# Reordering of the per-batch schedule on PE, ScalarE, VectorE and GpSimd: next-batch transposes, layernorm steps and first-layer matmuls interleaved more finely with the current batch's attention and FFN work

A Trainium2 kernel in raw Bass, reviewed for correctness before it was run.

## The reference

~~~python
import numpy as np
import jax
import jax.numpy as jnp
def _softmax(x, axis=-1):
    return jax.nn.softmax(x, axis=axis)
def _gelu(x):
    return jax.nn.gelu(x, approximate=True)
def _silu(x):
    return jax.nn.silu(x)
def _sigmoid(x):
    return jax.nn.sigmoid(x)
def _layernorm(x, axis=-1, eps=1e-05):
    m = jnp.mean(x, axis=axis, keepdims=True)
    v = jnp.var(x, axis=axis, keepdims=True)
    return (x - m) / jnp.sqrt(v + eps)
def _scatter_add(tgt, idx, src, axis=0):
    return tgt.at[idx].add(src)
def _segment_sum(src, seg, n):
    return jax.ops.segment_sum(src, seg, n)
kernel_name = 'mk_sandwich_d1_jaxref_r2_2f6a4d'
def setup_inputs(seed: int=0):
    np.random.seed(seed)
    _w = jnp.asarray
    def _L0_attn_setup():
        import jax, jax.numpy as jnp
        import numpy as np
        D_MODEL = 512
        D_STATE = 128
        key = jax.random.key(seed)
        ks = jax.random.split(key, 16)
        dm, ds = (D_MODEL, D_STATE)
        def lin(kw, kb, out_f, in_f):
            bound = 1.0 / np.sqrt(in_f)
            W = jax.random.uniform(kw, (out_f, in_f), jnp.float32, -bound, bound)
            b = jax.random.uniform(kb, (out_f,), jnp.float32, -bound, bound)
            return (W, b)
        x = jax.random.normal(ks[0], (8, 1024, dm), jnp.float32)
        A = jax.random.normal(ks[1], (ds, ds), jnp.float32) * 0.05
        B_w, B_b = lin(ks[2], ks[3], ds, dm)
        C_w, C_b = lin(ks[4], ks[5], dm, ds)
        D_w, D_b = lin(ks[6], ks[7], dm, dm)
        s_w1, s_b1 = lin(ks[8], ks[9], dm // 2, dm)
        s_w2, s_b2 = lin(ks[10], ks[11], ds, dm // 2)
        g_w, g_b = lin(ks[12], ks[13], dm, dm)
        return {'x': x, 'A': A, 'B_w': B_w, 'B_b': B_b, 'C_w': C_w, 'C_b': C_b, 'D_w': D_w, 'D_b': D_b, 's_w1': s_w1, 's_b1': s_b1, 's_w2': s_w2, 's_b2': s_b2, 'g_w': g_w, 'g_b': g_b}
    _L0_attn_in = _L0_attn_setup()
    def _L0_ffn_setup():
        import jax, jax.numpy as jnp
        import numpy as np
        D_MODEL = 512
        EXPERT_DIM = 256
        N_EXPERTS = 8
        TOP_K = 2
        def _sq_relu(h):
            return jnp.square(jax.nn.relu(h))
        key = jax.random.key(seed)
        ks = jax.random.split(key, 6)
        s = 0.02
        x = jax.random.normal(ks[0], (2, 1024, D_MODEL), dtype=jnp.float32)
        Ws1 = jax.random.normal(ks[1], (D_MODEL, EXPERT_DIM), dtype=jnp.float32) * s
        Ws2 = jax.random.normal(ks[2], (EXPERT_DIM, D_MODEL), dtype=jnp.float32) * s
        W1 = jax.random.normal(ks[3], (N_EXPERTS, D_MODEL, EXPERT_DIM), dtype=jnp.float32) * s
        W2 = jax.random.normal(ks[4], (N_EXPERTS, EXPERT_DIM, D_MODEL), dtype=jnp.float32) * s
        Wr = jax.random.normal(ks[5], (D_MODEL, N_EXPERTS), dtype=jnp.float32) * s
        return {'x': x, 'Ws1': Ws1, 'Ws2': Ws2, 'W1': W1, 'W2': W2, 'Wr': Wr}
    _L0_ffn_in = _L0_ffn_setup()
    _d = {'L0_attn_x': _L0_attn_in['x'], 'L0_attn_A': _L0_attn_in['A'], 'L0_attn_B_w': _L0_attn_in['B_w'], 'L0_attn_B_b': _L0_attn_in['B_b'], 'L0_attn_C_w': _L0_attn_in['C_w'], 'L0_attn_C_b': _L0_attn_in['C_b'], 'L0_attn_D_w': _L0_attn_in['D_w'], 'L0_attn_D_b': _L0_attn_in['D_b'], 'L0_attn_s_w1': _L0_attn_in['s_w1'], 'L0_attn_s_b1': _L0_attn_in['s_b1'], 'L0_attn_s_w2': _L0_attn_in['s_w2'], 'L0_attn_s_b2': _L0_attn_in['s_b2'], 'L0_attn_g_w': _L0_attn_in['g_w'], 'L0_attn_g_b': _L0_attn_in['g_b'], 'L0_ffn_Ws1': _L0_ffn_in['Ws1'], 'L0_ffn_Ws2': _L0_ffn_in['Ws2'], 'L0_ffn_W1': _L0_ffn_in['W1'], 'L0_ffn_W2': _L0_ffn_in['W2'], 'L0_ffn_Wr': _L0_ffn_in['Wr']}
    _x0 = _d['L0_attn_x']
    _d['L0_attn_x'] = jax.random.normal(jax.random.fold_in(jax.random.key(seed), 1), (8, 1024, 512), dtype=_x0.dtype)
    del _x0
    return _d
def reference(L0_attn_x, L0_attn_A, L0_attn_B_w, L0_attn_B_b, L0_attn_C_w, L0_attn_C_b, L0_attn_D_w, L0_attn_D_b, L0_attn_s_w1, L0_attn_s_b1, L0_attn_s_w2, L0_attn_s_b2, L0_attn_g_w, L0_attn_g_b, L0_ffn_Ws1, L0_ffn_Ws2, L0_ffn_W1, L0_ffn_W2, L0_ffn_Wr):
    def _L0_attn_ref(x, A, B_w, B_b, C_w, C_b, D_w, D_b, s_w1, s_b1, s_w2, s_b2, g_w, g_b):
        import jax, jax.numpy as jnp
        import numpy as np
        D_MODEL = 512
        D_STATE = 128
        s = jax.nn.sigmoid(jax.nn.silu(jnp.einsum('btd,hd->bth', x, s_w1) + s_b1) @ s_w2.T + s_b2)
        Bt = jnp.einsum('btd,sd->bts', x, B_w) + B_b
        u = Bt * s
        h0 = jnp.zeros((x.shape[0], A.shape[0]), x.dtype)
        def step(h, u_t):
            h = h @ A.T + u_t
            return (h, h)
        _, hs = jax.lax.scan(step, h0, jnp.swapaxes(u, 0, 1))
        hs = jnp.swapaxes(hs, 0, 1)
        y = jnp.einsum('bts,ds->btd', hs, C_w) + C_b + jnp.einsum('btd,ed->bte', x, D_w) + D_b
        gate = jax.nn.sigmoid(jnp.einsum('btd,ed->bte', x, g_w) + g_b)
        return y * gate
    def _L0_ffn_ref(x, Ws1, Ws2, W1, W2, Wr):
        import jax, jax.numpy as jnp
        import numpy as np
        D_MODEL = 512
        EXPERT_DIM = 256
        N_EXPERTS = 8
        TOP_K = 2
        def _sq_relu(h):
            return jnp.square(jax.nn.relu(h))
        shape = x.shape
        xf = x.reshape(-1, D_MODEL)
        out_shared = _sq_relu(xf @ Ws1) @ Ws2
        logits = xf @ Wr
        top_vals, top_idx = jax.lax.top_k(logits, TOP_K)
        rw = jax.nn.softmax(top_vals.astype(jnp.float32), axis=-1).astype(x.dtype)
        onehot = jax.nn.one_hot(top_idx, N_EXPERTS, dtype=x.dtype)
        prob = jnp.einsum('tk,tke->te', rw, onehot)
        prob = jnp.trunc(prob)
        h = _sq_relu(jnp.einsum('td,edf->tef', xf, W1))
        y = jnp.einsum('tef,efd->ted', h, W2)
        out_routed = jnp.einsum('ted,te->td', y, prob)
        return (out_shared + out_routed).reshape(shape)
    x = L0_attn_x
    x = x + _layernorm(_L0_attn_ref(_layernorm(x, axis=-1), L0_attn_A, L0_attn_B_w, L0_attn_B_b, L0_attn_C_w, L0_attn_C_b, L0_attn_D_w, L0_attn_D_b, L0_attn_s_w1, L0_attn_s_b1, L0_attn_s_w2, L0_attn_s_b2, L0_attn_g_w, L0_attn_g_b), axis=-1)
    x = x + _layernorm(_L0_ffn_ref(_layernorm(x, axis=-1), L0_ffn_Ws1, L0_ffn_Ws2, L0_ffn_W1, L0_ffn_W2, L0_ffn_Wr), axis=-1)
    return x
_drawn_inputs = setup_inputs
def setup_inputs(seed=0):
    import zlib
    import numpy as np
    out = dict(_drawn_inputs(seed))
    spreads = {}
    factors = {'L0_attn_B_b': 5.509, 'L0_attn_s_b1': 55.607, 'L0_attn_s_b2': 8.0, 'L0_attn_g_b': 6.637}
    for name, (base, spread) in spreads.items():
        noise = np.random.default_rng([zlib.crc32(name.encode()), seed]).standard_normal(out[name].shape)
        drawn = base * np.exp(spread * noise) if base else spread * noise
        out[name] = jnp.asarray(drawn.astype(out[name].dtype))
    for name, factor in factors.items():
        out[name] = (out[name] * factor).astype(out[name].dtype)
    return out
~~~

## The kernel before

This version passed the check below.

Parts that the change does not touch are left out, as marked.

~~~python
from contextlib import ExitStack
import concourse.bass as bass
from concourse import mybir
ALU = mybir.AluOpType
ACT = mybir.ActivationFunctionType
AX = mybir.AxisListType
F32 = mybir.dt.float32
F32R = mybir.dt.float32r
I32 = mybir.dt.int32
P = 128
EPS = 1e-5
def build(nc, x, A, AT, BwT, Bb, CwT, Cb, DwT, Db, s1T, s1b, s2T, s2b, gwT, gb, Ws1, Ws2, W1, W2, Wr, eye, out):
    NB, T, D = x.shape
    NS = A.shape[0]
    NE, _, FH = W1.shape
    KD = D // P
    KF = FH // P
    L = T // P
    MS = 4
    NM = L // MS
    assert NS == P and D == 512 and FH == 256 and L == 8 and T == P * L
    x_v = x.rearrange("b (c j) d -> b c j d", j=L)
    out_v = out.rearrange("b (c j) d -> b c j d", j=L)
    x1_dram = nc.dram_tensor("x1_scratch", [NB, T, D], F32).ap()
    x1_v = x1_dram.rearrange("b (c j) d -> b c j d", j=L)
    with ExitStack() as ctx:
        def sb(name, shape, dt=F32):
            return ctx.enter_context(nc.sbuf_tensor(name, shape, dt))
        def sem(name):
            return ctx.enter_context(nc.semaphore(name))
# ... lines 31 to 39 left out
        RC = 2 * NE
# ... lines 41 to 62 left out
        POW = [1, 2, 3, 4, 5, 6, 7, 8, 16, 24, 32, 64, 96, 128, 256, 384, 512]
# ... lines 64 to 84 left out
        TR = [ctx.enter_context(nc.psum_tensor(f"TR{i}", [P, 512], F32)) for i in range(2)]
        TM = [ctx.enter_context(nc.psum_tensor(f"TM{i}", [P, 512], F32)) for i in range(3)]
        FM = [ctx.enter_context(nc.psum_tensor(f"FM{i}", [P, 512], F32)) for i in range(2)]
        SC = ctx.enter_context(nc.psum_tensor("SC", [P, 512], F32))
        BODY = dict(g_done=L, scan_done=12, y_done=L, t_done=L, w1_done=NM * KF, r_done=NM, rt_done=NM, w2_done=L,
# ... lines 90 to 94 left out
        PREP = dict(ft_done=L, h_done=NM * KF, b_done=NM, s_done=NM,
# ... lines 96 to 98 left out
        S = {n: sem(n) for n in (*BODY, *PREP)}
# ... lines 100 to 112 left out
        EDGE = {n: sem("routed_" + n) for n in (
            "x_in", "o_ok", "o_st", "w_in0", "w_in1", "w_free", "ws_in", "var", "rs", "xn", "tr", "xt", "lg", "d", "e",
            "pr", "h", "hr", "hr1", "y", "acc")}
        def body_at(name, b, i=0):
            k = BODY[name]
            return b * k + (k if k == 16 else i + 1)
        def prep_at(name, n, i=0):
            k = PREP[name]
            return n * k + (k if k == 16 else i + 1)
# ... lines 122 to 134 left out
        PA = u_f[:, 384:512]
        PP = [sg[:, 0:128], sg[:, 128:256]]
        brow, grow = hf[:, 0, :], hf[:, 1, :]
        BIAS_ROWS = [(0, Cb, brow), (32, Cb, brow), (64, Db, brow), (96, Db, brow), (0, gb, grow), (32, gb, grow)]
        def kt(ap, n):
            return ap.rearrange("p (k n) -> p k n", n=n)
        R_hi = f2_hi[:, 0:KD * RC].rearrange("p (k c) -> p k c", c=RC)
        F2H = f2_hi[:, KD * RC:]
        SPLITS = [("s1", s1_w[0][:, :], s1_w[1][:, :]), ("b", b_w[0][:, :], b_w[1][:, :]),
                  ("s2", s2_w[0][:, :], s2_w[1][:, :]),
                  ("g", g_w[0][:, :], g_w[1][:, :]), ("d", d_w[0][:, :], d_w[1][:, :]),
                  ("c", c_w[0][:, :], c_w[1][:, :]),
                  ("f1", f1_w[0][:, :], f1_w[1][:, :]), ("f2", F2H, f2_lo[:, :])]
        GROUP = {"s1": 0, "b": 0, "s2": 0, "r": 0, "g": 1, "d": 2, "c": 3, "f1": 3, "f2": 3}
        LOADS = {0: 9, 1: 1, 2: 1, 3: 3}
        TM_RING = (3, ["g0", "g1", "z4", "z5", "g2", "z6", "z7", "g3", "y0", "g4", "y1", "g5", "y2", "g6", "y3", "g7",
                       "y4", "y5", "y6", "y7", "z0", "z1", "z2", "z3"])
        FM_RING = (2, ["w10", "w11", "r1", "h00", "h01", "b0", "s0", "w00", "w01", "r0", "h10", "h11", "b1", "s1"])
        TR_RING = (2, ["t0", "t1", "f0", "t2", "f1", "f2", "f3", "t3", "t4", "t5", "f4", "f5", "t6", "f6", "f7", "t7"])
        HF_RING = (2, ["w10", "w11", "r1", "h00", "h01", "w00", "w01", "r0", "h10", "h11"])
        for size, order in (TM_RING, FM_RING, TR_RING, HF_RING):
            assert len(order) % size == 0
        TAIL = {"w10", "w11", "r1", "z4", "z5", "z6", "z7"}
        PREPS = {"f", "h", "b", "s"}
        def shift(name):
            return -1 if name in TAIL else 1 if name[0] in PREPS else 0
        def slot(ring, name):
            size, order = ring
            return order.index(name) % size
        def before(ring, name, rep):
            size, order = ring
            i, back = order.index(name), 0
            while True:
                i -= size
# ... lines 169 to 174 left out
        def tm_bank(name):
            return TM[slot(TM_RING, name)]
        def fm_bank(name):
            return FM[slot(FM_RING, name)]
        def tr_bank(name):
# ... lines 180 to 191 left out
        TM_FREED = {"g": "gate_ok", "y": "v_ok", "z": "zn_ok"}
        FM_FREED = {"w": "relu_ok", "r": "lg_ok", "h": "h1_ok", "b": "u_ok", "s": "s_ok"}
        TR_FREED = {"t": "t_lo", "f": "ft_lo"}
        HF_FREED = {"w": "h2lo_ok", "r": "rt_done", "h": "h1lo_ok"}
        NT = NB * L
# ... lines 197 to 219 left out
        def _(eng):
            eng.dma_start(xin[:, :, :], x_v[0]).then_inc(S["xin_ld"], 16)
            eng.dma_start(kt(raw["s1"], FH), s1T.rearrange("(k p) n -> p k n", p=P)).then_inc(w_ld[0], 16)
            eng.dma_start(kt(raw["b"], NS), BwT.rearrange("(k p) n -> p k n", p=P)).then_inc(w_ld[0], 16)
            eng.dma_start(kt(raw["s2"], NS), s2T.rearrange("(k p) n -> p k n", p=P)).then_inc(w_ld[0], 16)
# ... lines 225 to 233 left out
            for row, src, dst in BIAS_ROWS:
                eng.dma_start(dst[row:row + 1, :], src[None, :]).then_inc(w_ld[4], 16)
            eng.dma_start(comb[0:NE, :], eye[0:NE, 0:NE]).then_inc(w_ld[4], 16)
            eng.dma_start(comb[NE:RC, :], eye[0:NE, 0:NE]).then_inc(w_ld[4], 16)
            eng.dma_start(kt(raw["d"], D), DwT.rearrange("(k p) n -> p k n", p=P)).then_inc(w_ld[2], 16)
            eng.dma_start(raw["c"], CwT).then_inc(w_ld[3], 16)
            eng.dma_start(kt(raw["f1"], FH), Ws1.rearrange("(k p) n -> p k n", p=P)).then_inc(w_ld[3], 16)
            eng.dma_start(kt(raw["f2"], D), Ws2.rearrange("(k p) n -> p k n", p=P)).then_inc(w_ld[3], 16)
            eng.wait_ge(setup_act, 8)
            eng.wait_ge(setup_dve, 8)
            def one_pass(b, rep):
                if rep + 1 < NB:
                    eng.wait_ge(S["ft_done"], prep_at("ft_done", b, L - 1))
                    eng.dma_start(xin[:, :, :], x_v[b + 1]).then_inc(S["xin_ld"], 16)
                for m in range(NM):
                    js = slice(m * MS, (m + 1) * MS)
                    if rep > 0:
                        if m == NM - 1:
                            eng.wait_ge(S["out_ok"], body_at("out_ok", b - 1, L - 1))
                            eng.dma_start(out_v[b - 1][:, js, :], work[:, js, :]).then_inc(S[f"out_st{m}"], 16)
                        eng.wait_ge(S["x1_st" + str(m)], body_at("x1_st" + str(m), b - 1))
                        if m < NM - 1:
# ... lines 256 to 293 left out
        def _(eng):
# ... lines 295 to 326 left out
            def scan_step(b, rep, i):
                if i == 0:
                    eng.wait_ge(S["u_ok"], prep_at("u_ok", b, NM - 1))
                    if rep > 0:
                        eng.wait_ge(S["top_ok"], body_at("top_ok", b - 1, 0))
# ... lines 332 to 375 left out
            def T(b, rep, j):
                wait_free(eng, TR_RING, f"t{j}", b, rep, TR_FREED)
                eng.wait_ge(S["xn2_ok"], body_at("xn2_ok", b, j))
                transposes(tr_bank(f"t{j}"), work[:, j, :]).then_inc(S["t_done"], 1)
            def FT(b, rep, j):
                wait_free(eng, TR_RING, f"f{j}", b, rep, TR_FREED)
                eng.wait_ge(S["xn_ok"], prep_at("xn_ok", b + 1, j))
                transposes(tr_bank(f"f{j}"), xin[:, j, :]).then_inc(S["ft_done"], 1)
            def W1f(b, rep, m, f):
                name = f"w{m}{f}"
                i = b + shift(name)
                if f == 0:
                    eng.wait_ge(S["t_hi"], body_at("t_hi", i, m * MS + MS - 1))
                    eng.wait_ge(S["t_lo"], body_at("t_lo", i, m * MS + MS - 1))
                wait_free(eng, FM_RING, name, b, rep, FM_FREED)
                for k in range(KD):
                    o = k * FH + f * P
# ... lines 393 to 395 left out
            def R(b, rep, m):
                wait_free(eng, FM_RING, f"r{m}", b, rep, FM_FREED)
                for k in range(KD):
                    w = f2_hi[:, k * RC:k * RC + P]
# ... lines 400 to 402 left out
            def RT(b, rep, m):
# ... lines 404 to 415 left out
                    r = eng.matmul(SC[:, s * NE:(s + 1) * NE], lg[:, s * P:(s + 1) * P], comb[:, :],
                                   start=True, stop=True)
                r.then_inc(S["rt_done"], 1)
            def W2(b, rep, j):
                m, s = divmod(j, MS)
                i = b + shift(f"z{j}")
                if s == 0:
                    eng.wait_ge(S["h2hi_ok"], body_at("h2hi_ok", i, KF * m + KF - 1))
                    eng.wait_ge(S["h2lo_ok"], body_at("h2lo_ok", i, KF * m + KF - 1))
                wait_free(eng, TM_RING, f"z{j}", b, rep, TM_FREED)
                for f in range(KF):
                    c = slice(s * P, (s + 1) * P)
                    r = mm3(tm_bank(f"z{j}")[:, :], (h2_hi[:, f, c], h2_lo[:, f, c]),
                            (F2H[:, f * D:(f + 1) * D], f2_lo[:, f * D:(f + 1) * D]), f == 0, f == KF - 1)
                r.then_inc(S["w2_done"], 1)
            def H(b, rep, m):
                eng.wait_ge(S["ft_hi"], prep_at("ft_hi", b + 1, m * MS + MS - 1))
                eng.wait_ge(S["ft_lo"], prep_at("ft_lo", b + 1, m * MS + MS - 1))
                js = slice(m * MS, (m + 1) * MS)
                for f in range(KF):
                    name = f"h{m}{f}"
                    wait_free(eng, FM_RING, name, b, rep, FM_FREED)
                    for k in range(KD):
                        o = k * FH + f * P
                        r = mm3(fm_bank(name)[:, :], [w[:, o:o + P] for w in s1_w],
                                (xT_hi[:, js, k, :], xT_lo[:, js, k, :]), k == 0, k == KD - 1)
                    r.then_inc(S["h_done"], 1)
            def B(b, rep, m):
                js = slice(m * MS, (m + 1) * MS)
                wait_free(eng, FM_RING, f"b{m}", b, rep, FM_FREED)
                for k in range(KD):
                    r = mm3(fm_bank(f"b{m}")[:, :], [w[:, k * NS:(k + 1) * NS] for w in b_w],
                            (xT_hi[:, js, k, :], xT_lo[:, js, k, :]), k == 0, k == KD - 1)
                r.then_inc(S["b_done"], 1)
            def SG(b, rep, m):
                wait_free(eng, FM_RING, f"s{m}", b, rep, FM_FREED)
                eng.wait_ge(S["h1hi_ok"], prep_at("h1hi_ok", b + 1, KF * m + KF - 1))
                eng.wait_ge(S["h1lo_ok"], prep_at("h1lo_ok", b + 1, KF * m + KF - 1))
                for f in range(KF):
                    r = mm3(fm_bank(f"s{m}")[:, :], [w[:, f * NS:(f + 1) * NS] for w in s2_w],
                            (h1_hi[:, f, :], h1_lo[:, f, :]), f == 0, f == KF - 1)
                r.then_inc(S["s_done"], 1)
# ... lines 458 to 478 left out
                    W2(*a, 6)
                scan_step(*a, 10)
                if tail:
                    W2(*a, 7)
                scan_step(*a, 11)
                G(*a, 3)
                if tail:
                    RT(*a, 1)
            def body(b, rep):
                a = (b, rep)
                prep = rep + 1 < NB
                Y(*a, 0)
                G(*a, 4)
                Y(*a, 1)
                G(*a, 5)
                Y(*a, 2)
                T(*a, 0)
                G(*a, 6)
                Y(*a, 3)
                T(*a, 1)
                G(*a, 7)
                if prep:
                    FT(*a, 0)
                Y(*a, 4)
                T(*a, 2)
                if prep:
                    FT(*a, 1)
                    FT(*a, 2)
                    FT(*a, 3)
                    H(*a, 0)
                T(*a, 3)
                Y(*a, 5)
                if prep:
                    B(*a, 0)
                    SG(*a, 0)
                W1f(*a, 0, 0)
                W1f(*a, 0, 1)
                R(*a, 0)
                Y(*a, 6)
                T(*a, 4)
                RT(*a, 0)
                Y(*a, 7)
                T(*a, 5)
                W2(*a, 0)
                W2(*a, 1)
                if prep:
                    FT(*a, 4)
                W2(*a, 2)
                W2(*a, 3)
                if prep:
                    FT(*a, 5)
                T(*a, 6)
                if prep:
                    FT(*a, 6)
                    FT(*a, 7)
                    H(*a, 1)
                T(*a, 7)
                if prep:
                    B(*a, 1)
                    SG(*a, 1)
            eng.wait_ge(setup_act, 9)
            eng.wait_ge(setup_dve, 11)
            for m in range(NM):
                for j in range(m * MS, (m + 1) * MS):
                    FT(-1, -1, j)
                H(-1, -1, m)
                B(-1, -1, m)
                SG(-1, -1, m)
            tail_and_scan(0, 0)
            body(0, 0)
            with eng.Fori(1, NB - 1) as b:
                tail_and_scan(b, 1)
                body(b, 1)
            tail_and_scan(NB - 1, NB - 1)
            body(NB - 1, NB - 1)
            for f in range(KF):
                W1f(NB, NB, 1, f)
            R(NB, NB, 1)
            for j in range(MS, L):
                W2(NB, NB, j)
            RT(NB, NB, 1)
# ... lines 560 to 587 left out
        def _(eng):
# ... lines 589 to 593 left out
            def gate(b, rep, j):
# ... lines 595 to 598 left out
                eng.activation(work[:, j, :], tm_bank(f"g{j}")[:, :], ACT.Sigmoid).then_inc(S["gate_ok"], 1)
            def hs(b, rep, j):
                if j < L - 1:
                    eng.wait_ge(S["scan_ok"], body_at("scan_ok", b, 5 + j))
# ... lines 603 to 605 left out
                eng.activation(hs_hi[:, j % 2, :], src, ACT.Copy).then_inc(S["hs_hi_ok"], 1)
            def t_hi(b, rep, j):
                eng.wait_ge(S["t_done"], body_at("t_done", b, j))
                if j == 0 and rep > 0:
# ... lines 610 to 612 left out
                eng.activation(x2T_hi[:, j % MS, :, :], tr_bank(f"t{j}")[:, :].rearrange("p (k n) -> p k n", n=P),
                               ACT.Copy).then_inc(S["t_hi"], 1)
            def ft_hi(b, rep, j):
                eng.wait_ge(S["ft_done"], prep_at("ft_done", b + 1, j))
                if rep >= 0:
                    eng.wait_ge(S["y_done"], body_at("y_done", b, j))
                eng.activation(xT_hi[:, j, :, :], tr_bank(f"f{j}")[:, :].rearrange("p (k n) -> p k n", n=P), ACT.Copy)\
                   .then_inc(S["ft_hi"], 1)
            def hidden(b, rep, m, f):
                name = f"w{m}{f}"
                i = b + shift(name)
                eng.wait_ge(S["w1_done"], body_at("w1_done", i, KF * m + f))
                wait_free(eng, HF_RING, name, b, rep, HF_FREED)
                eng.activation(hf_row(name), fm_bank(name)[:, :], ACT.Relu).then_inc(S["relu_ok"], 1)
                eng.wait_ge(S["relu_ok"], body_at("relu_ok", i, KF * m + f))
                eng.activation(hf_row(name), hf_row(name), ACT.Square).then_inc(S["sq_ok"], 1)
            def lg(b, rep, m):
                name = f"r{m}"
                eng.wait_ge(S["r_done"], body_at("r_done", b + shift(name), m))
                wait_free(eng, HF_RING, name, b, rep, HF_FREED)
                eng.activation(hf_row(name)[0:RC, :], fm_bank(name)[0:RC, :], ACT.Copy).then_inc(S["lg_ok"], 1)
            def sig(b, rep, m, f):
                name = f"h{m}{f}"
                eng.wait_ge(S["h_done"], prep_at("h_done", b + 1, KF * m + f))
                wait_free(eng, HF_RING, name, b, rep, HF_FREED)
                eng.activation(hf_row(name), fm_bank(name)[:, :], ACT.Sigmoid, bias=b_col[:, f:f + 1])\
                   .then_inc(S["sig_ok"], 1)
            def s_gate(b, rep, m):
                eng.wait_ge(S["s_done"], prep_at("s_done", b + 1, m))
                if m or rep >= 0:
                    eng.wait_ge(S["u_ok"], prep_at("u_ok", b + 1 if m else b, (m - 1) % NM))
                eng.activation(sg[:, :], fm_bank(f"s{m}")[:, :], ACT.Sigmoid, bias=b_col[:, 2:3])\
                   .then_inc(S["s_ok"], 1)
            def zn(b, rep, j):
                eng.wait_ge(S["z_nm"], body_at("z_nm", b + shift(f"z{j}"), j))
                eng.activation(work[:, j, :], tm_bank(f"z{j}")[:, :], ACT.Identity, bias=nmz[:, j:j + 1],
# ... lines 649 to 662 left out
                    zn(*a, 5)
                hs(*a, 0)
                hs(*a, 1)
                if tail:
                    zn(*a, 6)
                gate(*a, 3)
                if tail:
                    zn(*a, 7)
            def body(b, rep):
                a = (b, rep)
                prep = rep + 1 < NB
                hs(*a, 2)
                gate(*a, 4)
                hs(*a, 3)
                gate(*a, 5)
                hs(*a, 4)
                t_hi(*a, 0)
                gate(*a, 6)
                hs(*a, 5)
                t_hi(*a, 1)
                gate(*a, 7)
                if prep:
                    ft_hi(*a, 0)
                hs(*a, 6)
                t_hi(*a, 2)
                if prep:
                    ft_hi(*a, 1)
                    ft_hi(*a, 2)
                    ft_hi(*a, 3)
                    sig(*a, 0, 0)
                    sig(*a, 0, 1)
                t_hi(*a, 3)
                hs(*a, 7)
                if prep:
                    s_gate(*a, 0)
                hidden(*a, 0, 0)
                hidden(*a, 0, 1)
                lg(*a, 0)
                t_hi(*a, 4)
                t_hi(*a, 5)
                zn(*a, 0)
                zn(*a, 1)
                if prep:
                    ft_hi(*a, 4)
                zn(*a, 2)
                zn(*a, 3)
                if prep:
                    ft_hi(*a, 5)
                t_hi(*a, 6)
                if prep:
                    ft_hi(*a, 6)
                    ft_hi(*a, 7)
                    sig(*a, 1, 0)
                    sig(*a, 1, 1)
                t_hi(*a, 7)
                if prep:
                    s_gate(*a, 1)
            eng.wait_ge(setup_dve, 11)
            for m in range(NM):
                for j in range(m * MS, (m + 1) * MS):
                    ft_hi(-1, -1, j)
                for f in range(KF):
                    sig(-1, -1, m, f)
                s_gate(-1, -1, m)
            tail_and_scan(0, 0)
            body(0, 0)
            with eng.Fori(1, NB - 1) as b:
                tail_and_scan(b, 1)
                body(b, 1)
# ... lines 732 to 757 left out
        def _(eng):
# ... lines 759 to 765 left out
            def ln1_stats(n, j):
                if j == 0:
                    eng.wait_ge(S["xin_ld"], prep_at("xin_ld", n))
                stats(xin[:, j, :], 0, mv1[:, j, :])
                if j % MS == MS - 1:
                    m = j // MS
                    js = slice(m * MS, (m + 1) * MS)
                    eng.tensor_scalar(ve1[:, js], mv1[:, js, 1], EPS, None, ALU.add).then_inc(S["l1_var"], 1)
            def ln1_norm(n, j):
                eng.wait_ge(S["l1_rs"], prep_at("l1_rs", n, j // MS))
                eng.tensor_scalar(xin[:, j, :], xin[:, j, :], mv1[:, j, 0:1], rs1[:, j:j + 1],
                                  ALU.subtract, ALU.mult).then_inc(S["xn_ok"], 1)
            def scan_add(b, rep, i):
# ... lines 779 to 789 left out
                r.then_inc(S["scan_ok"], 1)
            def hs_low(b, rep, j):
                eng.wait_ge(S["hs_hi_ok"], body_at("hs_hi_ok", b, j))
                src = u[:, j, :] if j < L - 1 else carry[:, 1:P + 1]
                eng.tensor_tensor(hs_lo[:, j % 2, :], src, hs_hi[:, j % 2, :].bitcast(F32), ALU.subtract)\
                   .then_inc(S["hs_lo_ok"], 1)
            def attn(b, rep, j):
                eng.wait_ge(S["y_done"], body_at("y_done", b, j))
                eng.wait_ge(S["gate_ok"], body_at("gate_ok", b, j))
# ... lines 799 to 801 left out
                stats(work[:, j, :], 1, mvv[:, j, :])
                eng.tensor_scalar(rsv[:, j:j + 1], mvv[:, j, 1:2], EPS, None, ALU.add).then_inc(S["v_var"], 1)
            def attn_norm(b, rep, j):
                eng.wait_ge(S["v_rs"], body_at("v_rs", b, j))
                eng.tensor_scalar(work[:, j, :], work[:, j, :], mvv[:, j, 0:1], rsv[:, j:j + 1],
                                  ALU.subtract, ALU.mult).then_inc(S["vn_ok"], 1)
            def x1_stats(b, rep, j):
                eng.wait_ge(S["x1_ok"], body_at("x1_ok", b, j))
                stats(xres[:, j, :], 2, mvx[:, j, :])
                eng.tensor_scalar(rsx[:, j:j + 1], mvx[:, j, 1:2], EPS, None, ALU.add).then_inc(S["x1_var"], 1)
            def x1_norm(b, rep, j):
                eng.wait_ge(S["x1_rs"], body_at("x1_rs", b, j))
                eng.tensor_scalar(work[:, j, :], xres[:, j, :], mvx[:, j, 0:1], rsx[:, j:j + 1],
                                  ALU.subtract, ALU.mult).then_inc(S["xn2_ok"], 1)
            def low_of(dst, bank, hi):
                return eng.tensor_tensor(dst, bank[:, :].rearrange("p (k n) -> p k n", n=P), hi.bitcast(F32),
                                         ALU.subtract)
            def t_low(b, rep, j):
                eng.wait_ge(S["t_hi"], body_at("t_hi", b, j))
                low_of(x2T_lo[:, j % MS, :, :], tr_bank(f"t{j}"), x2T_hi[:, j % MS, :, :]).then_inc(S["t_lo"], 1)
# ... lines 822 to 824 left out
            def h1(b, rep, m, f):
# ... lines 826 to 831 left out
                if m or rep >= 0:
                    eng.wait_ge(S["s_done"], prep_at("s_done", b + 1 if m else b, (m - 1) % NM))
                eng.tensor_copy(h1_hi[:, f, :], h).then_inc(S["h1hi_ok"], 1)
            def u_of(b, rep, m):
                eng.wait_ge(S["s_ok"], prep_at("s_ok", b + 1, m))
                eng.wait_ge(S["b_done"], prep_at("b_done", b + 1, m))
                if rep >= 0:
                    eng.wait_ge(S["hs_hi_ok"], body_at("hs_hi_ok", b, min(m * MS + MS - 1, L - 2)))
                js = slice(m * MS, (m + 1) * MS)
                eng.scalar_tensor_tensor(out=u[:, js, :].rearrange("p a b -> p (a b)"), in0=fm_bank(f"b{m}")[:, :],
                                         scalar=b_col[:, 3:4], in1=sg[:, :], op0=ALU.add, op1=ALU.mult)\
                   .then_inc(S["u_ok"], 1)
            def h2(b, rep, m, f):
                name = f"w{m}{f}"
                i = b + shift(name)
# ... lines 847 to 851 left out
                eng.tensor_copy(h2_hi[:, f, :], hf_row(name)).then_inc(S["h2hi_ok"], 1)
            def top(b, rep, m):
                i = b + shift(f"r{m}")
                eng.wait_ge(S["rt_done"], body_at("rt_done", i, m))
# ... lines 856 to 860 left out
                link(eng.tensor_tensor(dif[:, bass.ds(i * L + m * MS, MS)], mx8[:, :, 1], mx8[:, :, 0], ALU.subtract))
            def z_stats(b, rep, j):
                i = b + shift(f"z{j}")
                eng.wait_ge(S["w2_done"], body_at("w2_done", i, j))
                stats(tm_bank(f"z{j}")[:, :], 3, mvz[:, j, :])
                eng.tensor_scalar(rsz[:, j:j + 1], mvz[:, j, 1:2], EPS, None, ALU.add).then_inc(S["z_var"], 1)
            def z_shift(b, rep, j):
                i = b + shift(f"z{j}")
                eng.wait_ge(S["z_rs"], body_at("z_rs", i, j))
                eng.scalar_tensor_tensor(out=nmz[:, j:j + 1], in0=mvz[:, j, 0:1], scalar=-1.0, in1=rsz[:, j:j + 1],
                                         op0=ALU.mult, op1=ALU.mult).then_inc(S["z_nm"], 1)
# ... lines 872 to 918 left out
                    z_shift(*a, 7)
                if prep:
                    ln1_stats(b + 1, 6)
                    ln1_stats(b + 1, 7)
                if tail:
                    top(*a, 1)
                if prep:
                    for j in range(MS):
                        ln1_norm(b + 1, j)
            def body(b, rep):
                a = (b, rep)
                prep = rep + 1 < NB
                attn(*a, 0)
                hs_low(*a, 2)
                attn_norm(*a, 0)
                if prep:
                    for j in range(MS, L):
                        ln1_norm(b + 1, j)
                for j in range(1, L):
                    attn(*a, j)
                    if j + 2 < L:
                        hs_low(*a, j + 2)
                    x1_stats(*a, j - 1)
                    attn_norm(*a, j)
                    x1_norm(*a, j - 1)
                    if j in (2, 3, 4):
                        t_low(*a, j - 2)
                    if j == 3 and prep:
                        ft_low(*a, 0)
                    if j == 4:
                        if prep:
                            ft_low(*a, 1)
                            ft_low(*a, 2)
                            ft_low(*a, 3)
                            h1(*a, 0, 0)
                            h1(*a, 0, 1)
                        t_low(*a, 3)
                    if j == 5:
                        if prep:
                            u_of(*a, 0)
                        h2(*a, 0, 0)
                        h2(*a, 0, 1)
                    if j == 6:
                        t_low(*a, 4)
                        top(*a, 0)
                    if j == 7:
                        t_low(*a, 5)
                z_stats(*a, 0)
                z_stats(*a, 1)
                x1_stats(*a, 7)
                z_shift(*a, 0)
                z_shift(*a, 1)
                x1_norm(*a, 7)
                if prep:
                    ft_low(*a, 4)
                z_stats(*a, 2)
                z_stats(*a, 3)
                z_shift(*a, 2)
                z_shift(*a, 3)
                if prep:
                    ft_low(*a, 5)
                t_low(*a, 6)
                if prep:
                    ft_low(*a, 6)
                    ft_low(*a, 7)
                    h1(*a, 1, 0)
                    h1(*a, 1, 1)
                t_low(*a, 7)
                if prep:
                    u_of(*a, 1)
            eng.memset(carry[:, 0:1], 0.0)
            for t in (ones2, bias_y, bias_g):
                r = eng.memset(t[:, :].bitcast(F32), 0.0)
            r.then_inc(setup_dve, 1)
            copied = [0]
            def copy_power(dst):
                copied[0] += 1
                eng.wait_ge(pw_mm, copied[0])
                eng.tensor_copy(dst, SC[:, 0:P]).then_inc(pw_cp, 1)
            idx = {k: i for i, k in enumerate(POW)}
            k = 1
            while k < POW[-1]:
                if 2 * k < POW[-1]:
# ... lines 1002 to 1054 left out
            eng.wait_ge(exp_ok, 1)
            eng.tensor_scalar(dif[:, :], dif[:, :], 1.0, None, ALU.add).then_inc(flag_dve, 1)
            eng.wait_ge(flag_dve, 1)
            eng.reciprocal(dif[:, :], dif[:, :]).then_inc(flag_dve, 1)
            eng.wait_ge(flag_dve, 2)
            eng.tensor_scalar(dif[:, :], dif[:, :], 1.0, None, ALU.is_ge).then_inc(flag_dve, 1)
            eng.wait_ge(flag_dve, 3)
            eng.tensor_reduce(flag[:, 0:1], dif[:, :], AX.X, ALU.max).then_inc(flag_dve, 1)
            eng.wait_ge(flag_pool, 1)
            eng.tensor_copy(flag_i[:, :], flag[:, 1:2]).then_inc(flag_ok, 1)
            def routed_norm(dst, src):
                link(eng.bn_stats(st6[:, 0, :], src))
                link(eng.bn_aggr(q_mv, st6[:, 0, :]))
                eng.tensor_scalar(q_rs, q_mv[:, 1:2], EPS, None, ALU.add).then_inc(EDGE["var"], 1)
                take(eng, "rs")
                return eng.tensor_scalar(dst, src, q_mv[:, 0:1], q_rs, ALU.subtract, ALU.mult)
# ... lines 1071 to 1095 left out
        def _(eng):
            eng.memset(negh[:, :], -0.5).then_inc(pchain, 1)
            eng.wait_ge(pchain, 1)
            def power(dst, src, n):
                return eng.tensor_tensor(dst, src, negh[:, 0:n], ALU.pow)
            def ln1_rs(n, m):
                eng.wait_ge(S["l1_var"], prep_at("l1_var", n, m))
                js = slice(m * MS, (m + 1) * MS)
                power(rs1[:, js], ve1[:, js], MS).then_inc(S["l1_rs"], 1)
            def v_rs(b, j):
                eng.wait_ge(S["v_var"], body_at("v_var", b, j))
                power(rsv[:, j:j + 1], rsv[:, j:j + 1], 1).then_inc(S["v_rs"], 1)
            def x1_rs(b, j):
                eng.wait_ge(S["x1_var"], body_at("x1_var", b, j))
                power(rsx[:, j:j + 1], rsx[:, j:j + 1], 1).then_inc(S["x1_rs"], 1)
            def z_rs(b, j):
                eng.wait_ge(S["z_var"], body_at("z_var", b, j))
                power(rsz[:, j:j + 1], rsz[:, j:j + 1], 1).then_inc(S["z_rs"], 1)
            def x1(b, j):
                if j % MS == 0:
# ... lines 1116 to 1118 left out
                eng.tensor_tensor(xres[:, j, :], work[:, j, :], xres[:, j, :], ALU.add).then_inc(S["x1_ok"], 1)
            def outs(b, j):
                eng.wait_ge(S["zn_ok"], body_at("zn_ok", b, j))
                eng.tensor_tensor(work[:, j, :], work[:, j, :], xres[:, j, :], ALU.add).then_inc(S["out_ok"], 1)
            def h1_low(n, m, f):
                name, i = f"h{m}{f}", KF * m + f
                eng.wait_ge(S["h1hi_ok"], prep_at("h1hi_ok", n, i))
                eng.tensor_tensor(h1_lo[:, f, :], hf_row(name), h1_hi[:, f, :].bitcast(F32),
                                  ALU.subtract).then_inc(S["h1lo_ok"], 1)
            def h2_low(b, m, f):
                name, i = f"w{m}{f}", KF * m + f
                eng.wait_ge(S["h2hi_ok"], body_at("h2hi_ok", b, i))
                eng.tensor_tensor(h2_lo[:, f, :], hf_row(name), h2_hi[:, f, :].bitcast(F32),
                                  ALU.subtract).then_inc(S["h2lo_ok"], 1)
            def tail(b, ln1):
                h2_low(b, 1, 0)
                h2_low(b, 1, 1)
                z_rs(b, 4)
                if ln1 is not None:
                    ln1_rs(ln1, 0)
                z_rs(b, 5)
                outs(b, 4)
                z_rs(b, 6)
                outs(b, 5)
                z_rs(b, 7)
                outs(b, 6)
                outs(b, 7)
                if ln1 is not None:
                    ln1_rs(ln1, 1)
            def body(b, rep):
                prep = rep + 1 < NB
                v_rs(b, 0)
                x1(b, 0)
                for j in range(1, L):
                    v_rs(b, j)
                    x1_rs(b, j - 1)
                    x1(b, j)
                    if j == 4 and prep:
                        h1_low(b + 1, 0, 0)
                        h1_low(b + 1, 0, 1)
                    if j == 5:
                        h2_low(b, 0, 0)
                        h2_low(b, 0, 1)
                z_rs(b, 0)
                z_rs(b, 1)
                x1_rs(b, 7)
                outs(b, 0)
                outs(b, 1)
                z_rs(b, 2)
                z_rs(b, 3)
                outs(b, 2)
                outs(b, 3)
                if prep:
                    h1_low(b + 1, 1, 0)
                    h1_low(b + 1, 1, 1)
            for m in range(NM):
                ln1_rs(0, m)
            for m in range(NM):
                for f in range(KF):
                    h1_low(0, m, f)
            for m in range(NM):
                ln1_rs(1, m)
            body(0, 0)
            with eng.Fori(1, NB - 1) as b:
                tail(b - 1, b + 1)
                body(b, 1)
            tail(NB - 2, None)
            body(NB - 1, NB - 1)
            tail(NB - 1, None)
            eng.wait_ge(flag_dve, 4)
            eng.partition_all_reduce(flag[:, 1:2], flag[:, 0:1], P, bass.bass_isa.ReduceOp.max).then_inc(flag_pool, 1)
# ... lines 1190 to 1193 left out
def kernel(**inputs):
# ... lines 1195 to 1202 left out
    def give(name, array):
        array = np.ascontiguousarray(array)
        arrays[name] = array
        args.append(nc.dram_tensor(name, array.shape, mybir.dt.from_np(array.dtype), kind="ExternalInput").ap())
# ... lines 1207 to 1212 left out
    out = nc.dram_tensor("out_0", a["x"].shape, F32, kind="ExternalOutput").ap()
# ... lines 1214 to 1217 left out
~~~

## The change

The change spreads the preparation of batch b+1 (`FT`, `ft_hi`, `ft_low`, `ln1_norm`, `H`, `h1`, `h1_low`) more evenly through the body of batch b, so that PE always has independent matmuls between dependent attention and FFN steps. `TR_RING` takes the new issue order of the transposes, and `H` is split per half `f` so that the two halves can be placed separately around `W2(*a, 3)`. The VectorE loop over `j` is unrolled by hand and the ScalarE and GpSimd programs are reordered to follow it. The arithmetic is meant to stay the same.

~~~diff
--- before.py
+++ after.py
@@ -149,9 +149,9 @@
         LOADS = {0: 9, 1: 1, 2: 1, 3: 3}
         TM_RING = (3, ["g0", "g1", "z4", "z5", "g2", "z6", "z7", "g3", "y0", "g4", "y1", "g5", "y2", "g6", "y3", "g7",
                        "y4", "y5", "y6", "y7", "z0", "z1", "z2", "z3"])
         FM_RING = (2, ["w10", "w11", "r1", "h00", "h01", "b0", "s0", "w00", "w01", "r0", "h10", "h11", "b1", "s1"])
-        TR_RING = (2, ["t0", "t1", "f0", "t2", "f1", "f2", "f3", "t3", "t4", "t5", "f4", "f5", "t6", "f6", "f7", "t7"])
+        TR_RING = (2, ["f0", "t0", "f1", "t1", "f2", "f3", "t2", "t3", "f4", "f5", "t4", "t5", "f6", "f7", "t6", "t7"])
         HF_RING = (2, ["w10", "w11", "r1", "h00", "h01", "w00", "w01", "r0", "h10", "h11"])
         for size, order in (TM_RING, FM_RING, TR_RING, HF_RING):
             assert len(order) % size == 0
         TAIL = {"w10", "w11", "r1", "z4", "z5", "z6", "z7"}
@@ -427,20 +427,20 @@
                     c = slice(s * P, (s + 1) * P)
                     r = mm3(tm_bank(f"z{j}")[:, :], (h2_hi[:, f, c], h2_lo[:, f, c]),
                             (F2H[:, f * D:(f + 1) * D], f2_lo[:, f * D:(f + 1) * D]), f == 0, f == KF - 1)
                 r.then_inc(S["w2_done"], 1)
-            def H(b, rep, m):
-                eng.wait_ge(S["ft_hi"], prep_at("ft_hi", b + 1, m * MS + MS - 1))
-                eng.wait_ge(S["ft_lo"], prep_at("ft_lo", b + 1, m * MS + MS - 1))
+            def H(b, rep, m, f):
+                name = f"h{m}{f}"
+                if f == 0:
+                    eng.wait_ge(S["ft_hi"], prep_at("ft_hi", b + 1, m * MS + MS - 1))
+                    eng.wait_ge(S["ft_lo"], prep_at("ft_lo", b + 1, m * MS + MS - 1))
+                wait_free(eng, FM_RING, name, b, rep, FM_FREED)
                 js = slice(m * MS, (m + 1) * MS)
-                for f in range(KF):
-                    name = f"h{m}{f}"
-                    wait_free(eng, FM_RING, name, b, rep, FM_FREED)
-                    for k in range(KD):
-                        o = k * FH + f * P
-                        r = mm3(fm_bank(name)[:, :], [w[:, o:o + P] for w in s1_w],
-                                (xT_hi[:, js, k, :], xT_lo[:, js, k, :]), k == 0, k == KD - 1)
-                    r.then_inc(S["h_done"], 1)
+                for k in range(KD):
+                    o = k * FH + f * P
+                    r = mm3(fm_bank(name)[:, :], [w[:, o:o + P] for w in s1_w],
+                            (xT_hi[:, js, k, :], xT_lo[:, js, k, :]), k == 0, k == KD - 1)
+                r.then_inc(S["h_done"], 1)
             def B(b, rep, m):
                 js = slice(m * MS, (m + 1) * MS)
                 wait_free(eng, FM_RING, f"b{m}", b, rep, FM_FREED)
                 for k in range(KD):
@@ -490,49 +490,57 @@
                 Y(*a, 0)
                 G(*a, 4)
                 Y(*a, 1)
                 G(*a, 5)
+                if prep:
+                    FT(*a, 0)
                 Y(*a, 2)
                 T(*a, 0)
                 G(*a, 6)
+                if prep:
+                    FT(*a, 1)
                 Y(*a, 3)
                 T(*a, 1)
                 G(*a, 7)
                 if prep:
-                    FT(*a, 0)
+                    FT(*a, 2)
                 Y(*a, 4)
+                if prep:
+                    FT(*a, 3)
+                Y(*a, 5)
                 T(*a, 2)
                 if prep:
-                    FT(*a, 1)
-                    FT(*a, 2)
-                    FT(*a, 3)
-                    H(*a, 0)
+                    H(*a, 0, 0)
+                    H(*a, 0, 1)
                 T(*a, 3)
-                Y(*a, 5)
                 if prep:
                     B(*a, 0)
                     SG(*a, 0)
+                Y(*a, 6)
+                if prep:
+                    FT(*a, 4)
                 W1f(*a, 0, 0)
                 W1f(*a, 0, 1)
                 R(*a, 0)
-                Y(*a, 6)
+                if prep:
+                    FT(*a, 5)
+                Y(*a, 7)
                 T(*a, 4)
                 RT(*a, 0)
-                Y(*a, 7)
+                W2(*a, 0)
                 T(*a, 5)
-                W2(*a, 0)
+                if prep:
+                    FT(*a, 6)
                 W2(*a, 1)
                 if prep:
-                    FT(*a, 4)
+                    FT(*a, 7)
                 W2(*a, 2)
+                T(*a, 6)
+                if prep:
+                    H(*a, 1, 0)
                 W2(*a, 3)
                 if prep:
-                    FT(*a, 5)
-                T(*a, 6)
-                if prep:
-                    FT(*a, 6)
-                    FT(*a, 7)
-                    H(*a, 1)
+                    H(*a, 1, 1)
                 T(*a, 7)
                 if prep:
                     B(*a, 1)
                     SG(*a, 1)
@@ -540,9 +548,10 @@
             eng.wait_ge(setup_dve, 11)
             for m in range(NM):
                 for j in range(m * MS, (m + 1) * MS):
                     FT(-1, -1, j)
-                H(-1, -1, m)
+                for f in range(KF):
+                    H(-1, -1, m, f)
                 B(-1, -1, m)
                 SG(-1, -1, m)
             tail_and_scan(0, 0)
             body(0, 0)
@@ -674,46 +683,50 @@
                 hs(*a, 2)
                 gate(*a, 4)
                 hs(*a, 3)
                 gate(*a, 5)
+                if prep:
+                    ft_hi(*a, 0)
                 hs(*a, 4)
                 t_hi(*a, 0)
                 gate(*a, 6)
+                if prep:
+                    ft_hi(*a, 1)
                 hs(*a, 5)
                 t_hi(*a, 1)
                 gate(*a, 7)
                 if prep:
-                    ft_hi(*a, 0)
+                    ft_hi(*a, 2)
                 hs(*a, 6)
+                if prep:
+                    ft_hi(*a, 3)
+                hs(*a, 7)
                 t_hi(*a, 2)
                 if prep:
-                    ft_hi(*a, 1)
-                    ft_hi(*a, 2)
-                    ft_hi(*a, 3)
                     sig(*a, 0, 0)
                     sig(*a, 0, 1)
                 t_hi(*a, 3)
-                hs(*a, 7)
                 if prep:
                     s_gate(*a, 0)
+                    ft_hi(*a, 4)
                 hidden(*a, 0, 0)
                 hidden(*a, 0, 1)
                 lg(*a, 0)
+                if prep:
+                    ft_hi(*a, 5)
                 t_hi(*a, 4)
                 t_hi(*a, 5)
+                if prep:
+                    ft_hi(*a, 6)
+                    ft_hi(*a, 7)
                 zn(*a, 0)
                 zn(*a, 1)
-                if prep:
-                    ft_hi(*a, 4)
+                t_hi(*a, 6)
                 zn(*a, 2)
+                if prep:
+                    sig(*a, 1, 0)
                 zn(*a, 3)
                 if prep:
-                    ft_hi(*a, 5)
-                t_hi(*a, 6)
-                if prep:
-                    ft_hi(*a, 6)
-                    ft_hi(*a, 7)
-                    sig(*a, 1, 0)
                     sig(*a, 1, 1)
                 t_hi(*a, 7)
                 if prep:
                     s_gate(*a, 1)
@@ -930,60 +943,91 @@
                 prep = rep + 1 < NB
                 attn(*a, 0)
                 hs_low(*a, 2)
                 attn_norm(*a, 0)
-                if prep:
-                    for j in range(MS, L):
-                        ln1_norm(b + 1, j)
-                for j in range(1, L):
-                    attn(*a, j)
-                    if j + 2 < L:
-                        hs_low(*a, j + 2)
-                    x1_stats(*a, j - 1)
-                    attn_norm(*a, j)
-                    x1_norm(*a, j - 1)
-                    if j in (2, 3, 4):
-                        t_low(*a, j - 2)
-                    if j == 3 and prep:
-                        ft_low(*a, 0)
-                    if j == 4:
-                        if prep:
-                            ft_low(*a, 1)
-                            ft_low(*a, 2)
-                            ft_low(*a, 3)
-                            h1(*a, 0, 0)
-                            h1(*a, 0, 1)
-                        t_low(*a, 3)
-                    if j == 5:
-                        if prep:
-                            u_of(*a, 0)
-                        h2(*a, 0, 0)
-                        h2(*a, 0, 1)
-                    if j == 6:
-                        t_low(*a, 4)
-                        top(*a, 0)
-                    if j == 7:
-                        t_low(*a, 5)
+                attn(*a, 1)
+                hs_low(*a, 3)
+                x1_stats(*a, 0)
+                attn_norm(*a, 1)
+                x1_norm(*a, 0)
+                if prep:
+                    ft_low(*a, 0)
+                attn(*a, 2)
+                hs_low(*a, 4)
+                x1_stats(*a, 1)
+                attn_norm(*a, 2)
+                x1_norm(*a, 1)
+                t_low(*a, 0)
+                if prep:
+                    ln1_norm(b + 1, 4)
+                    ft_low(*a, 1)
+                attn(*a, 3)
+                hs_low(*a, 5)
+                x1_stats(*a, 2)
+                attn_norm(*a, 3)
+                x1_norm(*a, 2)
+                t_low(*a, 1)
+                if prep:
+                    ln1_norm(b + 1, 5)
+                    ft_low(*a, 2)
+                attn(*a, 4)
+                hs_low(*a, 6)
+                if prep:
+                    ft_low(*a, 3)
+                x1_stats(*a, 3)
+                attn_norm(*a, 4)
+                x1_norm(*a, 3)
+                if prep:
+                    ln1_norm(b + 1, 6)
+                attn(*a, 5)
+                hs_low(*a, 7)
+                t_low(*a, 2)
+                x1_stats(*a, 4)
+                attn_norm(*a, 5)
+                x1_norm(*a, 4)
+                if prep:
+                    ln1_norm(b + 1, 7)
+                    h1(*a, 0, 0)
+                    h1(*a, 0, 1)
+                t_low(*a, 3)
+                if prep:
+                    u_of(*a, 0)
+                attn(*a, 6)
+                x1_stats(*a, 5)
+                attn_norm(*a, 6)
+                x1_norm(*a, 5)
+                if prep:
+                    ft_low(*a, 4)
+                h2(*a, 0, 0)
+                h2(*a, 0, 1)
+                if prep:
+                    ft_low(*a, 5)
+                attn(*a, 7)
+                x1_stats(*a, 6)
+                attn_norm(*a, 7)
+                x1_norm(*a, 6)
+                t_low(*a, 4)
+                top(*a, 0)
                 z_stats(*a, 0)
+                t_low(*a, 5)
+                x1_stats(*a, 7)
+                if prep:
+                    ft_low(*a, 6)
                 z_stats(*a, 1)
-                x1_stats(*a, 7)
                 z_shift(*a, 0)
+                x1_norm(*a, 7)
                 z_shift(*a, 1)
-                x1_norm(*a, 7)
-                if prep:
-                    ft_low(*a, 4)
+                if prep:
+                    ft_low(*a, 7)
                 z_stats(*a, 2)
+                t_low(*a, 6)
+                z_shift(*a, 2)
+                if prep:
+                    h1(*a, 1, 0)
                 z_stats(*a, 3)
-                z_shift(*a, 2)
+                if prep:
+                    h1(*a, 1, 1)
                 z_shift(*a, 3)
-                if prep:
-                    ft_low(*a, 5)
-                t_low(*a, 6)
-                if prep:
-                    ft_low(*a, 6)
-                    ft_low(*a, 7)
-                    h1(*a, 1, 0)
-                    h1(*a, 1, 1)
                 t_low(*a, 7)
                 if prep:
                     u_of(*a, 1)
             eng.memset(carry[:, 0:1], 0.0)
@@ -1133,13 +1177,13 @@
             def tail(b, ln1):
                 h2_low(b, 1, 0)
                 h2_low(b, 1, 1)
                 z_rs(b, 4)
-                if ln1 is not None:
-                    ln1_rs(ln1, 0)
                 z_rs(b, 5)
                 outs(b, 4)
                 z_rs(b, 6)
+                if ln1 is not None:
+                    ln1_rs(ln1, 0)
                 outs(b, 5)
                 z_rs(b, 7)
                 outs(b, 6)
                 outs(b, 7)
@@ -1152,26 +1196,27 @@
                 for j in range(1, L):
                     v_rs(b, j)
                     x1_rs(b, j - 1)
                     x1(b, j)
-                    if j == 4 and prep:
+                    if j == 5 and prep:
                         h1_low(b + 1, 0, 0)
                         h1_low(b + 1, 0, 1)
-                    if j == 5:
+                    if j == 6:
                         h2_low(b, 0, 0)
                         h2_low(b, 0, 1)
                 z_rs(b, 0)
+                x1_rs(b, 7)
                 z_rs(b, 1)
-                x1_rs(b, 7)
                 outs(b, 0)
+                z_rs(b, 2)
                 outs(b, 1)
-                z_rs(b, 2)
+                outs(b, 2)
+                if prep:
+                    h1_low(b + 1, 1, 0)
                 z_rs(b, 3)
-                outs(b, 2)
+                if prep:
+                    h1_low(b + 1, 1, 1)
                 outs(b, 3)
-                if prep:
-                    h1_low(b + 1, 1, 0)
-                    h1_low(b + 1, 1, 1)
             for m in range(NM):
                 ln1_rs(0, m)
             for m in range(NM):
                 for f in range(KF):
~~~

## The check

The check is the build for the chip, then a run in the instruction-level simulator with its race detector on. The run must end, and the outputs must be finite and agree with the reference within bounds. The ways it can end:

A. it passes
B. a data race: two accesses to the same memory (SBUF, PSUM or DRAM) that nothing orders, a PSUM bank conflict among them
C. a semaphore race: a wait that different increments can meet, or an increment or clear that is not ordered with a wait and can change what the wait sees
D. deadlock or hang: instructions wait on each other for ever, whether the build finds the cycle, the simulator stops, or the run times out
E. NaN or inf turns up in an output or on the way
F. wrong values: finite, but they differ from the reference by more than the check allows
G. a read of memory that was never written or still holds another tile's data, or an access out of bounds
H. the build refuses the kernel: no space, an operand or instruction that the hardware rules do not allow, or a check of the builder such as low-precision accumulation
I. the chip stops the program with an error

## The review, before the run

Every engine runs its queue in order and blocks on `wait_ge`. The main risk of a pure reorder is therefore a cycle between queues, followed by a ring order that no longer matches issue order.

**Rings.**
- The new PE body issues f0 t0 f1 t1 f2 f3 t2 t3 f4 f5 t4 t5 f6 f7 t6 t7, which is exactly `TR_RING`. Bank reuse stays guarded by `t_lo` and `ft_lo`.
- TM order is y0 g4 y1 g5 y2 g6 y3 g7 y4 y5 y6 y7 z0 z1 z2 z3, as in `TM_RING`.
- FM order is h00 h01 b0 s0 w00 w01 r0 h10 h11 b1 s1, as in `FM_RING`.
- HF order on ScalarE is h00 h01 w00 w01 r0 h10 h11, unchanged.

**Buffers.**
- `xT_hi[:, j]` is overwritten only after `y_done` for j, and each G(j) precedes Y(j) on PE. `ft_low` follows `ft_hi`. Safe.
- `xin`: `ln1_norm` 4 to 7 still run in index order, each before its `FT` through `xn_ok`. Safe.
- `u`: `u_of(0)` comes after `hs_low(3)` on VectorE and waits for `hs_hi_ok`; its wait on `b_done` also covers the read in `hs_low(3)`, since PE waits for `hs_lo_ok` in `Y(*a, 3)` ahead of `B(*a, 0)`. Safe.
- `h1_hi`/`h1_lo` are rewritten only after the earlier `s_done`. Safe.
- Increment counts per trip are unchanged: `h_done` is still 4 and `ft_done` still 8.

**Queues, first part of the body.**
- FT3 needs `t_lo` 1, which needs `x1_norm(1)` and T1. That resolves.
- SG0 needs `h1_low(0,*)`, now after `x1(b, 5)` on GpSimd. `attn_norm(5)` precedes `h1(0,*)` on VectorE, so that resolves.
- `lg(0)` needs `h2lo_ok`, then `h2(0,0)`, then `ft_low(4)`, whose `ft_hi(4)` is earlier on ScalarE. That resolves.
- In the GpSimd `tail`, `ln1_rs(ln1, 0)` moves after `z_rs` 5 and 6. The steps that now stand ahead of it need `z_stats(5)`, `z_shift(4)` (through `zn(4)`) and `z_stats(6)`, all ahead of `ln1_norm(b + 1, 0)` on VectorE, and the old order already forced `ln1_stats(3)` ahead of `z_shift(5)`, so that is safe.

**Queues, end of the body.** This place deserves the least trust.
- ScalarE runs `zn(2)`, `sig(1,0)`, `zn(3)`, `sig(1,1)`, `t_hi(7)`.
- VectorE runs `z_shift(2)`, `h1(1,0)`, `z_stats(3)`, `h1(1,1)`, `z_shift(3)`, `t_low(7)`.

The (1,0) pair agrees: `z_shift(2)` frees `zn(2)`, then `sig(1,0)` frees `h1(1,0)`. The (1,1) pair does not:
- `zn(3)` waits on `eng.wait_ge(S["z_nm"], body_at("z_nm", b + shift(f"z{j}"), j))`. For b = 0 and j = 3 that is 4, and only `z_shift(3)` makes the fourth increment.
- `z_shift(3)` sits behind `h1(1,1)` on VectorE.
- `h1(1,1)` multiplies by the sigmoid that `sig(1,1)` leaves in `hf_row("h11")`, so it must wait for `sig_ok`. Its first lines are left out, but no other producer exists. With four per batch, the target is 1·4 + 3 + 1 = 8. The prologue gave 4 and `h00`, `h01`, `h10` bring it to 7.
- `sig(1,1)` is the eighth increment and sits behind `zn(3)` on ScalarE.

This is a two-engine cycle. ScalarE stops at `z_nm` 3 of 4 and VectorE at `sig_ok` 7 of 8. PE cannot break it: `H(*a, 1, 1)` completes, then `B(*a, 1)` and `SG(*a, 1)` wait on `h1` results. GpSimd passes `z_rs(b, 3)` and blocks in `h1_low(b + 1, 1, 1)`.

It happens in the first `body(0, 0)`, since `prep = rep + 1 < NB` holds there. The old code ran `z_shift(3)` before both `h1(1,*)`, so it had no such cycle. The trace found no unordered access before this point.

**Numerics.** No formula, dtype or layout changes.

Chances: A 4%, B 2%, C 1%, D 90%, E 0.5%, F 1%, G 0.5%, H 0.5%, I 0.5%.

Forecast: D

## The result

The version deadlocked.

~~~text
DeadlockException: Deadlock detected!
simulate(): machine quiescent with 9 timeline(s) still parked — deadlock:
  core 0 I-2584: parked on SemWait { wait: SyncWait { sync_type: semaphore, id: 125, ant_name: Some("z_nm"), wait_mode: sem_ge_imm, wait_value: Some(4), wait_reg: None }, receive_overhead_ns: 8 }
  core 0 I-2586: parked on DeviceAcquire { device: Engine { engine: Activation, component: WAIT_STAGE }, role: OTHER, parts: DeviceParts { mask: 65535, mode: 0 } }
  core 0 I-3637: parked on SemWait { wait: SyncWait { sync_type: semaphore, id: 144, ant_name: Some("sig_ok"), wait_mode: sem_ge_imm, wait_value: Some(8), wait_reg: None }, receive_overhead_ns: 7 }
  core 0 I-3639: parked on DeviceAcquire { device: Engine { engine: DVE, component: WAIT_STAGE }, role: OTHER, parts: DeviceParts { mask: 65535, mode: 0 } }
  core 0 I-4867: parked on SemWait { wait: SyncWait { sync_type: semaphore, id: 150, ant_name: Some("h1hi_ok"), wait_mode: sem_ge_imm, wait_value: Some(8), wait_reg: None }, receive_overhead_ns: 35 }
  core 0 I-4869: parked on DeviceAcquire { device: Engine { engine: Pool, component: WAIT_STAGE }, role: OTHER, parts: DeviceParts { mask: 65535, mode: 0 } }
  core 0 I-4871: parked on DeviceAcquire { device: Engine { engine: Pool, component: WAIT_STAGE }, role: OTHER, parts: DeviceParts { mask: 65535, mode: 0 } }
  core 0 I-87: parked on SemWait { wait: SyncWait { sync_type: semaphore, id: 132, ant_name: Some("out_ok"), wait_mode: sem_ge_imm, wait_value: Some(4), wait_reg: None }, receive_overhead_ns: 0 }
  core 0 I-987: parked on SemWait { wait: SyncWait { sync_type: semaphore, id: 149, ant_name: Some("h1_ok"), wait_mode: sem_ge_imm, wait_value: Some(8), wait_reg: None }, receive_overhead_ns: 12 }
  Core 0: DVE waits for ACT, ACT waits for DVE.
  The program has branches, so an instruction said to be still to come may never run.
  Core 0: DVE is stuck at I-3637 (TensorScalarPtr, kernel.py:842): sig_ok (Sem144) is 7 and must be >= 8. ACT I-2587 (Activation, kernel.py:647) would add 1, but comes 2 instructions after I-2584, where ACT is stuck; 4 more instructions would add to it.
  Core 0: ACT is stuck at I-2584 (Activation, kernel.py:657): z_nm (Sem125) is 3 and must be >= 4. DVE I-3642 (TensorScalarPtr, kernel.py:883) would add 1, but comes 3 instructions after I-3637, where DVE is stuck; 20 more instructions would add to it.
  Core 0: PE is stuck at I-987 (EventSemaphore, just before kernel.py:296): h1_ok (Sem149) is 7 and must be >= 8. DVE I-3637 (TensorScalarPtr, kernel.py:842) would add 1, but DVE is stuck at it; 4 more instructions would add to it.
[cut]
~~~

## The repair

A later version passed the same check. Against the failing version:

~~~diff
--- before.py
+++ after.py
@@ -718,21 +718,20 @@
                 if prep:
                     ft_hi(*a, 6)
                     ft_hi(*a, 7)
                 zn(*a, 0)
                 zn(*a, 1)
                 t_hi(*a, 6)
                 zn(*a, 2)
                 if prep:
                     sig(*a, 1, 0)
+                    sig(*a, 1, 1)
                 zn(*a, 3)
-                if prep:
-                    sig(*a, 1, 1)
                 t_hi(*a, 7)
                 if prep:
                     s_gate(*a, 1)
             eng.wait_ge(setup_dve, 11)
             for m in range(NM):
                 for j in range(m * MS, (m + 1) * MS):
                     ft_hi(-1, -1, j)
                 for f in range(KF):
                     sig(-1, -1, m, f)
~~~

## Why

The fault is a cycle between two in-order queues at the end of `body(0, 0)`, made by opposite orders for the same two pairs of steps.

On ScalarE the changed code queues `zn(*a, 3)` first and `sig(*a, 1, 1)` after it. On VectorE it queues `h1(*a, 1, 1)` first and `z_shift(*a, 3)` after it.

- `zn(*a, 3)` waits for `z_nm`, which only `z_shift` increments.
- `h1(*a, 1, 1)` waits for `sig_ok`, which only `sig` increments.

So ScalarE's earlier step needs VectorE's later step, and VectorE's earlier step needs ScalarE's later step.

**The numbers.** `body_at` gives b·8 + j + 1. For b = 0 and j = 3 the target on `z_nm` is 4. `z_shift` 0 to 2 have brought it to 3. `prep_at` for batch 1, index KF·1 + 1 = 3, gives 1·4 + 3 + 1 = 8 on `sig_ok`. The prologue supplied 4, and `h00`, `h01` and `h10` supplied three more, so it stands at 7.

The tool reports the same values. "z_nm (Sem125) is 3 and must be >= 4" at the ScalarE instruction I-2584, and "sig_ok (Sem144) is 7 and must be >= 8" at the VectorE instruction I-3637. It places the missing increments 2 instructions behind the first and 3 behind the second.

**The other queues are victims.**
- GpSimd has run `z_rs(b, 3)` and stands in `h1_low(b + 1, 1, 1)`, waiting for `h1hi_ok` 8, which `h1(1,1)` has not given. `outs(b, 3)` is behind it.
- I-87 waits for `out_ok` 4. The fourth increment is `outs(b, 3)`.
- PE waits for `h1_ok` 8, with 7 present. In `FM_RING`, `s1` follows two places after `h11`, so this fits the bank wait at the start of `SG(*a, 1)`. `B(*a, 1)` follows `h10` and needs only 7.

The DeviceAcquire lines name wait stages of Activation, DVE and Pool. They add no further semaphore wait.

The version before had no such cycle. VectorE ran `z_shift(*a, 3)` before both `h1(*a, 1, …)`, and ScalarE ran `zn(*a, 3)` before both `sig(*a, 1, …)`. Both queues finished the z step first. The change put `h1(*a, 1, 1)` ahead of `z_shift(*a, 3)` on VectorE but left `sig(*a, 1, 1)` after `zn(*a, 3)` on ScalarE.

**The repair** moves one call. `sig(*a, 1, 1)` now stands directly after `sig(*a, 1, 0)`, ahead of `zn(*a, 3)`. The chain then runs one way: `sig(1,1)`, `h1(1,1)`, `z_shift(3)`, `zn(3)`.

The move adds no new cycle at this point. `sig(1,1)` needs `H(*a, 1, 1)`, which on PE follows `W2(*a, 3)`. In `TM_RING`, `z3` stands three places after `z0`, so `W2(*a, 3)` needs the bank freed by `zn(*a, 0)`, which is earlier on ScalarE. The row for `h11` follows `r0` in `HF_RING` and needs `rt_done` from `RT(*a, 0)`, earlier on PE.

This cures the fault: the order changes, no wait is dropped, and the repaired version passed the same check. The new `TR_RING`, the split of `H`, the moved `FT` and `ft_low` steps and the GpSimd changes all stay in the passing version, so none of them causes a failure by itself.

Moving `z_shift(*a, 3)` ahead of `h1(*a, 1, 1)` on VectorE should also break the cycle; not run. The log cannot say whether the failing version had a second fault behind this stop. The pass after a one-call move speaks against one in the rest of the schedule.

## On a chip

It would hang on a chip as well, though none was run: the Trainium skill, page "TensorE: Matmul & The Clock Gate", says that the ScalarE and VectorE queues are strict FIFO, so neither engine could reach the increment the other needs. The skill's page "Debugging Trainium Hangs" lists unsatisfiable semaphore waits as a cause of kernel hangs, so the run would be expected to end in an execution timeout.

## The review in hindsight

The forecast was right, and so was the named cause. The step that decided it was to write the end of the ScalarE and VectorE bodies side by side and match each wait with the call that increments it. The (1,0) pair agreed and the (1,1) pair did not. The counts it gave, `z_nm` 3 of 4 and `sig_ok` 7 of 8, are the ones in the tool's message, and so is the stop of GpSimd in `h1_low(b + 1, 1, 1)`.

One imprecision is in a side remark: "then `B(*a, 1)` and `SG(*a, 1)` wait on `h1` results". By `FM_RING`, `b1` reuses the bank of `h10` and needs `h1_ok` 7, which had been reached. Only `s1`, which reuses the bank of `h11`, needs 8, and 8 is the value PE is parked on. Counting two places back in the ring would have separated the two. The remark does not affect the conclusion that PE cannot break the cycle.

## What to carry to other kernels

When a change interleaves two dependency chains that both cross the same two in-order engines, write both queues side by side and check that in no pair of crossing steps does each engine have its waiting step ahead of the step that the other engine needs. A step moved forward on the consuming engine needs its producer on the other engine to stand ahead of anything that waits on what the first engine now does later. Compute the wait targets for the first trip and compare them with the increments that can be reached: two counts, each short because its missing increment is behind the other waiter, are a deadlock even if every total is right.
